# A change to a kernel

A Trainium2 kernel in raw Bass. Each change is traced through the code before it is run; then its result is given, and at the end why.

## The inputs

From the reference program:

~~~python
kernel_name = 'mk_cond_seq_d1_seqx_r4_a1ac83'
~~~

The reference program's inputs, by name, type and shape:

~~~text
x: float32 [8, 512, 256]
cond_1024: float32 [8, 256]
L0_cond_ln1_w: float32 [256]
L0_cond_ln1_b: float32 [256]
L0_cond_ln2_w: float32 [256]
L0_cond_ln2_b: float32 [256]
L0_cond_wq: float32 [256, 256]
L0_cond_bq: float32 [256]
L0_cond_wk: float32 [256, 256]
L0_cond_bk: float32 [256]
L0_cond_wv: float32 [256, 256]
L0_cond_bv: float32 [256]
L0_cond_wo: float32 [256, 256]
L0_cond_bo: float32 [256]
L0_cond_wt_attn: float32 [256, 512]
L0_cond_bt_attn: float32 [512]
L0_cond_wt_ffn: float32 [256, 512]
L0_cond_bt_ffn: float32 [512]
L0_cond_w1: float32 [256, 1024]
L0_cond_b1: float32 [1024]
L0_cond_w2: float32 [1024, 256]
L0_cond_b2: float32 [256]
~~~

## The kernel

This version passes the check below. Parts that the changes do not touch are left out, as marked.

~~~python
from contextlib import ExitStack
import concourse.bass as bass
from concourse import mybir
F32 = mybir.dt.float32
F32R = mybir.dt.float32r
ALU = mybir.AluOpType
ACT = mybir.ActivationFunctionType
AX = mybir.AxisListType
P = 128
N_HEADS = 16
EPS = 1e-5
def cond_transformer_block(nc, x, cond, ln1_w, ln1_b, ln2_w, ln2_b, wq, bq, wk, bk, wv, bv, wo, bo,
                           wt_attn, bt_attn, wt_ffn, bt_ffn, w1, b1, w2, b2, out):
    B, S, D = x.shape
    F = w1.shape[1]
    HD = D // N_HEADS
    T = S // P
    C = D // P
    FT = F // P
    G = 4
    UB = N_HEADS // G
    UNITS = B * UB
    TILES = G * T
    LAG = 2
    K_A = 4 * HD + 1
# ... lines 26 to 32 stand in the diff
        def sb(name, shape, dt=F32):
            return ctx.enter_context(nc.sbuf_tensor(name, shape, dt))
        def sem(name):
            return ctx.enter_context(nc.semaphore(name))
        resid = sb("resid", [P, B, T, D])
        wqkv = {}
# ... lines 39 to 42 left out
        q_stack = sb("q_stack", [P, UB, G, S], F32R)
        k_stack = sb("k_stack", [P, UB, G, S], F32R)
        probs = sb("probs", [P, 2, G, S])
        v_ones = sb("v_ones", [P, T, VH * N_HEADS + VW - VH])
        with nc.sbuf_tensor("xhat", [P, T, D], F32) as xhat:
            pass
        at_hi, at_lo = sb("at_hi", [P, C, S // 2], F32R), sb("at_lo", [P, C, S // 2], F32R)
        xm_hi, xm_lo = sb("xm_hi", [P, C, S], F32R), sb("xm_lo", [P, C, S], F32R)
        q_hi, q_lo = sb("q_hi", [P, S], F32R), sb("q_lo", [P, S])
        k_hi, k_lo = sb("k_hi", [P, S], F32R), sb("k_lo", [P, S])
# ... lines 53 to 55 left out
        bo_eff = sb("bo_eff", [P, B, D])
        b2_bc = sb("b2_bc", [P, D])
        ident = sb("ident", [P, P])
# ... lines 59 to 64 left out
        n_vec = 4 * C + C + 2 * 2 * C + FT
        vec_cols = sb("vec_cols", [P, n_vec + 2 * C])
        cond_cols = sb("cond_cols", [P, C, B])
        mod = sb("mod", [P, 2, 2 * C, B])
        gain = sb("gain", [P, 2, C, B])
        offs = sb("offs", [P, 2, C, B])
        offs_hi, offs_lo = sb("offs_hi", [P, C, B], F32R), sb("offs_lo", [P, C, B], F32R)
        qk_bias = sb("qk_bias", [P, 2 * C, B])
        v_bias = sb("v_bias", [P, C, B])
        b1_eff = sb("b1_eff", [P, FT, B])
        gain_now = sb("gain_now", [P, 2, C])
        qk_bias_now = sb("qk_bias_now", [P, 2 * C])
        b1_now = sb("b1_now", [P, 2, FT])
        w_raw = resid[:, 4:6, :, :].rearrange("p b t d -> p (b t) d").rearrange("p (n c) d -> p n c d", c=C)
        wt_raw = resid[:, 6:8, :, :].rearrange("p b t d -> p b (t d)").rearrange("p n (c f) -> p n c f", c=C)
        vec_rows, qk_rows, qk_rows_p = attn[0:n_vec, 0, 0:P], attn[0:2 * C, 1, 0:P], attn[0:2 * C, 2, 0:P]
        cond_rows = attn[0:B, 3, :]
        bo_bc = pv_sb[:, 0:D]
        probs_flat = probs[:, :, :, :].rearrange("p a g s -> p (a g s)")
        w1_raw = probs_flat[:, 0:C * F].rearrange("p (c f) -> p c f", c=C)
        w2_raw = probs_flat[:, C * F:C * F + FT * D].rearrange("p (f d) -> p f d", f=FT)
        h_full = probs[:, 0, :, :]
# ... lines 87 to 92 stand in the diff
        turn = ctx.enter_context(nc.psum_tensor("turn", [P, S], F32))
# ... lines 94 to 104 stand in the diff
        max_in = [sem("max_even_in"), sem("max_odd_in")]
        scores_ok, shifted_ok, pv_ok = sem("scores_ok"), sem("shifted_ok"), sem("pv_ok")
        max_turned, pv_turned = sem("max_turned"), sem("pv_turned")
        qk_mm, v_mm, x_turned, attn_turned, wo_mm = (sem("qk_mm"), sem("v_mm"), sem("x_turned"),
                                                     sem("attn_turned"), sem("wo_mm"))
        max_ok, m_lo_ok, qk_lo_ok, xm_lo_ok = sem("max_ok"), sem("m_lo_ok"), sem("qk_lo_ok"), sem("xm_lo_ok")
        recip_ok, attn_ok, at_lo_ok, x1_ok = sem("recip_ok"), sem("attn_ok"), sem("at_lo_ok"), sem("x1_ok")
        bn_ok, stats_ok, xhat_ok = sem("bn_ok"), sem("stats_ok"), sem("xhat_ok")
        gain_ok, qk_bias_ok, gain2_ok, b1_ok = sem("gain_ok"), sem("qk_bias_ok"), sem("gain2_ok"), sem("b1_ok")
        exp_ok, m_hi_ok, qk_ok, xm_hi_ok = sem("exp_ok"), sem("m_hi_ok"), sem("qk_ok"), sem("xm_hi_ok")
        pv_sb_ok, at_hi_ok, v_next_ok = sem("pv_sb_ok"), sem("at_hi_ok"), sem("v_next_ok")
        var_eps_ok, rstd_ok, resid_ok, v_ok = sem("var_eps_ok"), sem("rstd_ok"), sem("resid_ok"), sem("v_ok")
# ... lines 117 to 123 left out
        x_v = x.rearrange("b (p t) d -> p b (t d)", t=T)
        out_v = out.rearrange("b (p t) d -> p b (t d)", t=T)
        def live(n, end):
            return not isinstance(n, int) or 0 <= n < end
        def wait(eng, s, value):
            if not isinstance(value, int) or value > 0:
                eng.wait_ge(s, value)
# ... lines 131 to 143 left out
        at = {}
# ... lines 145 to 150 left out
        assert row == n_vec
        def by_head_in_unit(ap):
            return ap.rearrange("p (u h d) -> p u d h", u=2, h=G)
        def in_order(ap):
            return ap.rearrange("p (u d h) -> p u d h", u=2, h=G)
# ... lines 156 to 170 stand in the diff
                for g in range(UB):
                    u = UB * i + g + 1
                    slot, m = (g + 1) % UB, ((g + 1) % UB) // 2
                    if live(u, UNITS):
# ... lines 175 to 188 stand in the diff
                    for n, part in enumerate(parts):
                        sp.dma_start(stack[HD * n:HD * n + HD, slot, :, :].bitcast(F32),
                                     part[rows, :]).then_inc(stack_in[slot % 2], 16)
            def load_max(u, slot):
                wait(sp, m_lo_ok, u + 1)
                for n, part in enumerate((m_hi, m_lo)):
# ... lines 195 to 205 stand in the diff
        @block.gpsimd
        def _(pool):
            pool.memset(ident[:, :], 0.0).then_inc(ident_zero, 1)
            pool.wait_ge(ident_zero, 1)
            pool.affine_select(out=ident[:, :], in_=ident[:, :], compare_op=ALU.not_equal, fill=1.0, base=0,
# ... lines 211 to 219 left out
            def add_bias(b, bias, done):
                r = resid[:, one(b), :, :].rearrange("p b t d -> p (b t) d")
                pool.tensor_tensor(r, r, bias, ALU.add).then_inc(done, 1)
            def split_qk(b, n):
                hi, lo = ((q_hi, q_lo), (k_hi, k_lo))[n % 2]
                wait(pool, qk_ok, 4 * b + n + 1)
                pool.tensor_tensor(lo[:, :], lo[:, :], hi[:, :].bitcast(F32), ALU.subtract).then_inc(qk_lo_ok, 1)
            def place_values(b):
# ... lines 228 to 233 stand in the diff
                    one_each = rows[:, :, HD:VH].to_broadcast([P, N_HEADS, HD])
                    pool.tensor_tensor(rows[:, :, 0:HD], v, one_each, ALU.mult).then_inc(v_ok, 1)
            def add_bo(b):
# ... lines 237 to 248 stand in the diff
            pool.tensor_tensor(w1_lo[:, :, :], w1_raw, w1_hi[:, :, :].bitcast(F32), ALU.subtract).then_inc(mlp_lo_ok, 1)
            pool.tensor_tensor(w2_lo[:, :, :], w2_raw, w2_hi[:, :, :].bitcast(F32), ALU.subtract).then_inc(mlp_lo_ok, 1)
            def batch(i):
                if live(i + 1, B):
                    inverse_root(i + 1, stats_ok, var_eps_ok, rstd_ok)
                elif live(i, B):
                    wait(pool, xhat_ok, B)
# ... lines 256 to 268 left out
            def mlp(j, _):
                if live(j, B):
                    for f in range(FT):
# ... lines 272 to 277 left out
                        wait(pool, h_ok, n + 1)
                        wait(pool, w2_mm, n - HB + 1)
                        pool.tensor_tensor(h_lo[:, f % HB, :], h_full[:, f % HB, :],
                                           h_hi[:, f % HB, :].bitcast(F32), ALU.subtract).then_inc(h_lo_ok, 1)
            over_mlp_batches(pool, mlp)
# ... lines 283 to 299 stand in the diff
                u = UB * b + 2 * (n // 2)
# ... lines 301 to 309 stand in the diff
                wait(act, v_ok, T * b)
                act.copy(v_next[:, 2 * half:2 * half + 2, :],
                         work[:, :].rearrange("p (t d) -> p t d", t=2)).then_inc(v_next_ok, 1)
            def take_attn(b, half):
                wait(act, attn_turned, 2 * b + half + 1)
                act.copy(at_hi[:, :, :], work[:, :].rearrange("p (c s) -> p c s", c=C)).then_inc(at_hi_ok, 1)
# ... lines 316 to 319 left out
            def batch(i):
                for g in range(UB):
                    s = UB * i + g
                    for t in range(TILES):
                        kt, h = t // G, t % G
                        if live(s - LAG, UNITS):
                            u = s - LAG
                            wait(act, shifted_ok, TILES * u + t + 1)
                            if h == 0:
# ... lines 329 to 335 stand in the diff
                            wait(act, max_turned, s)
                            if live(s - 2, UNITS):
                                wait(act, max_in[g % 2], (16 * (s - 2 + 2 - g % 2)) if isinstance(s, int)
                                     else 64 * i + 16 * (g - g % 2))
                            act.copy(m_hi[:, :], turn[0:TILES, 0:P]).then_inc(m_hi_ok, 1)
# ... lines 341 to 363 stand in the diff
                                            by_head_in_unit(src[:, c, P * m:P * m + P]))
# ... lines 365 to 372 stand in the diff
            over_batches(act, batch)
            def take_y(j, c, par):
                wait(act, x2_turned, 2 * j + c + 1)
                wait(act, gain2_ok, j + 1)
                act.activation(ym[par][0][:, c, :], (turn, work)[c][:, :], ACT.Identity,
                               scale=gain_now[:, 1, c:c + 1]).then_inc(ym_hi_ok, 1)
# ... lines 379 to 406 left out
        def _(dve):
            def take_stats(b, tiles, bn):
                for t in tiles:
                    last = dve.bn_stats(stats[:, t, :], resid[:, one(b), t, :].rearrange("p b d -> p (b d)"))
                if T - 1 in tiles:
                    last.then_inc(bn, 1)
            def mean_variance(b, done):
                for t in range(T):
                    last = dve.bn_aggr(mean_var[:, t, :], stats[:, t, :])
                last.then_inc(done, 1)
            def normalise(b, tiles, root, turned, done):
                if 0 in tiles:
                    wait(dve, root, b + 1)
                    wait(dve, turned, 2 * b)
                for t in tiles:
                    last = dve.tensor_scalar(xhat[:, t, :], resid[:, one(b), t, :].rearrange("p b d -> p (b d)"),
                                             mean_var[:, t, 0:1], rstd[:, t:t + 1], ALU.subtract, ALU.mult)
                if T - 1 in tiles:
                    last.then_inc(done, 1)
            def columns(b):
                wait(dve, xm_lo_ok, 2 * b)
                wait(dve, xm_hi_ok, 2 * b)
                dve.tensor_copy(gain_now[:, 0, :, None], gain[:, 0, :, one(b)]).then_inc(gain_ok, 1)
# ... lines 430 to 438 stand in the diff
                dve.tensor_tensor(at_lo[:, :, :], work[:, :].rearrange("p (c s) -> p c s", c=C),
                                  at_hi[:, :, :].bitcast(F32), ALU.subtract).then_inc(at_lo_ok, 1)
            def take_x1(b, half):
                wait(dve, wo_mm, 2 * b + half + 1)
                wait(dve, resid_ok, b + 1)
                r = resid[:, one(b), 2 * half:2 * half + 2, :].rearrange("p b t d -> p (b t) d")
                dve.tensor_tensor(r, work[:, :].rearrange("p (t d) -> p t d", t=2), r, ALU.add).then_inc(x1_ok, 1)
# ... lines 446 to 449 left out
            def take_pv(u, unit, b):
                wait(dve, pv_turned, u + 1)
                tile = turn[:, :].rearrange("p (t h w) -> p t h w", t=T, w=VW)
                dve.reciprocal(recip[:, :, :], tile[:, :, :, HD]).then_inc(recip_ok, 1)
                wait(dve, recip_ok, u + 1)
                if unit == 0:
                    wait(dve, attn_turned, 2 * b)
# ... lines 457 to 503 stand in the diff
                            last = dve.tensor_tensor(in_order(lo[:, c, k]), by_head_in_unit(src[:, c, k]),
                                                     in_order(hi[:, c, k]), ALU.subtract)
# ... lines 506 to 529 stand in the diff
                    for t in range(TILES):
                        if live(s, UNITS):
                            wait(dve, scores_ok, TILES * s + t + 1)
                            if t == 0:
# ... lines 534 to 539 stand in the diff
                            take_pv(s - 3, (g + 1) % UB, i if g == 3 else i - 1)
                        if live(i + 1, B):
                            if (g, t) == (0, 2):
                                wait(dve, x_in[1], 16)
                                if not isinstance(i, int) or i > 0:
                                    wait(dve, x_in[2], 16)
                            if g == 0 and t in (2, 3, 4, 6):
                                take_stats(i + 1, ((2, 3, 4, 6).index(t),), bn_ok)
                            if (g, t) == (0, 7):
                                wait(dve, bn_ok, i + 2)
                                columns(i + 1)
                                mean_variance(i + 1, stats_ok)
                            if g == 0 and t >= TILES - T:
# ... lines 553 to 565 stand in the diff
                wait(dve, ym_hi_ok, 2 * j)
                dve.tensor_copy(gain_now[:, 1, :, None], gain[:, 1, :, one(j)]).then_inc(gain2_ok, 1)
                wait(dve, h_ok, FT * (j - 1))
                dve.tensor_copy(b1_now[:, par, :, None], b1_eff[:, :, one(j)]).then_inc(b1_ok, 1)
            def take_y(j, c, par):
# ... lines 571 to 602 left out
        def _(pe):
            TERMS = ((0, 0), (0, 1), (1, 0))
            def product(dst, lhs, rhs):
                n = len(lhs) * len(TERMS)
                k = 0
                for left, right in zip(lhs, rhs):
                    for a, b in TERMS:
                        last = pe.matmul(dst, left[a], right[b], start=(k == 0), stop=(k == n - 1))
                        k += 1
                return last
            def parts(pair, *index):
# ... lines 614 to 628 stand in the diff
                    k = P * (2 * half + t)
                    last = product(work[:, D * t:D * t + D], [parts(xm, ALL, c, slice(k, k + P)) for c in range(C)],
                                   [parts(wqkv["v"], ALL, c, ALL) for c in range(C)])
                last.then_inc(v_mm, 1)
            def turn_attn(b, half):
                wait(pe, attn_ok, UB * (b + 1))
                for c in range(C):
                    for t in range(2):
                        k = P * (2 * c + t)
                        last = pe.transpose(work[:, k:k + P], attn[:, 2 * half + t, P * c:P * c + P], ident[:, :])
# ... lines 639 to 668 left out
            def batch(i):
                for g in range(UB):
                    s = UB * i + g
                    for t in range(TILES):
# ... lines 673 to 681 left out
                        if live(s - LAG, UNITS):
                            u, slot = s - LAG, (g + LAG) % UB
                            if t == 0:
                                wait(pe, max_in[slot % 2], 32 * (u // 2 + 1) if isinstance(u, int)
                                     else 64 * i + 32 * (g // 2))
                            wait(pe, exp_ok, TILES * u + t - 1)
# ... lines 688 to 694 stand in the diff
                        if t == 2 and live(s - 3, UNITS):
                            sum_values(s - 3, (g + 1) % UB, T - 1, i if g == 3 else i - 1)
                        if t in (6, 10, 14) and live(s - LAG, UNITS):
# ... lines 698 to 748 stand in the diff
            pe.wait_ge(rows_perm, 1)
            pe.transpose(turn[:, 0:n_vec], vec_rows, ident[0:n_vec, 0:n_vec])
            pe.transpose(turn[:, n_vec:n_vec + 2 * C], qk_rows_p, ident[0:2 * C, 0:2 * C])
            for c in range(C):
                last = pe.transpose(turn[:, 64 + B * c:64 + B * c + B], attn[0:B, 3, P * c:P * c + P],
# ... lines 754 to 803 stand in the diff
                wait(pe, ym_lo_ok, 2 * j - 1 + c)
                for t in range(T):
                    last = pe.transpose((turn, work)[c][:, P * t:P * t + P], xhat[:, t, P * c:P * c + P],
                                        ident[:, :])
                last.then_inc(x2_turned, 1)
# ... lines 809 to 859 left out
~~~

## The check

Each version is built for the chip and then run in the instruction-level simulator with its race detector on. The run must end, and the outputs must be finite and agree with the reference within bounds. A version can fail by a data race, a semaphore race, a deadlock, NaN or inf, wrong values, a read of memory that it has not written, or a refusal by the build. The simulator fills memory that was never written with NaN and refuses most reads of bytes that still belong to an earlier tile.

## Change 1, to the kernel above

~~~diff
--- before.py
+++ after.py
@@ -26,7 +26,7 @@
     K_B = K_A + 2
     VH = HD + 1
     VW = 32
-    TV = 8
+    TV = 12
     HB = 4
     assert S == 512 and D == 256 and HD == 16 and F == 1024
     with ExitStack() as ctx:
@@ -87,6 +87,7 @@
         h_hi = q_stack[:, 0, :, :]
         h_lo = q_stack[:, 1, :, :]
         ym = [(xm_hi[:, :, :], xm_lo[:, :, :]), (k_stack[:, 0, 0:C, :], k_stack[:, 1, 0:C, :])]
+        VB, MOD = FT * B, FT * B + C * B
         scores = [ctx.enter_context(nc.psum_tensor(f"scores{n}", [P, S], F32)) for n in range(3)]
         shifted = [ctx.enter_context(nc.psum_tensor(f"shifted{n}", [P, S], F32)) for n in range(2)]
         pv = ctx.enter_context(nc.psum_tensor("pv", [P, S], F32))
@@ -94,11 +95,12 @@
         work = ctx.enter_context(nc.psum_tensor("work", [P, S], F32))
         sums = [shifted, (scores[2], pv)]
         x_in = [sem("x0_in"), sem("x1_in"), sem("x4_in")]
-        vec_in, cond_in, wt_in, raw_in = sem("vec_in"), sem("cond_in"), sem("wt_in"), sem("raw_in")
+        vec_in, cond_in = sem("vec_in"), sem("cond_in")
+        wt_in, raw_in, raw_vo_in = [sem("wt_attn_in"), sem("wt_ffn_in")], sem("raw_qk_in"), sem("raw_vo_in")
         mlp_in, bc_in, qk_rows_in = sem("mlp_in"), sem("bc_in"), sem("qk_rows_in")
         ident_zero, ident_ok, consts_ok = sem("ident_zero"), sem("ident_ok"), sem("consts_ok")
         rows_turned, cols_ok, mod_mm, mod_step = sem("rows_turned"), sem("cols_ok"), sem("mod_mm"), sem("mod_step")
-        rows_perm = sem("rows_perm")
+        rows_perm, v_ones_ok = sem("rows_perm"), sem("v_ones_ok")
         bias_mm, bias_ok, u_mm, u_ok = sem("bias_mm"), sem("bias_ok"), sem("u_mm"), sem("u_ok")
         w_hi_ok, w_lo_ok, mlp_hi_ok, mlp_lo_ok = sem("w_hi_ok"), sem("w_lo_ok"), sem("mlp_hi_ok"), sem("mlp_lo_ok")
         stack_in = [sem("stack_even_in"), sem("stack_odd_in")]
@@ -156,15 +158,19 @@
         block = ctx.enter_context(nc.Block())
         @block.sync
         def _(sp):
+            sp.dma_start(resid[:, 0, :, :], x_v[:, 0, :].rearrange("p (t d) -> p t d", t=T)).then_inc(x_in[0], 16)
             sp.dma_start(cond_rows, cond).then_inc(cond_in, 16)
             for name, v, n in vectors:
                 sp.dma_start(attn[at[name]:at[name] + n, 0, 0:P],
                              v.rearrange("(n p) -> n p", p=P)).then_inc(vec_in, 16)
             sp.dma_start(attn[0:C, 1, 0:P], bq.rearrange("(n p) -> n p", p=P)).then_inc(qk_rows_in, 16)
             sp.dma_start(attn[C:2 * C, 1, 0:P], bk.rearrange("(n p) -> n p", p=P)).then_inc(qk_rows_in, 16)
-            sp.dma_start(resid[:, 0, :, :], x_v[:, 0, :].rearrange("p (t d) -> p t d", t=T)).then_inc(x_in[0], 16)
-            for n, w in enumerate((wq, wk, wv, wo)):
-                sp.dma_start(w_raw[:, n, :, :], w.rearrange("(c p) f -> p c f", p=P)).then_inc(raw_in, 16)
+            for n, w in ((2, wv), (3, wo)):
+                sp.dma_start(w_raw[:, n, :, :], w.rearrange("(c p) f -> p c f", p=P)).then_inc(raw_vo_in, 16)
+            sp.dma_start(bo_bc, bo.rearrange("(a d) -> a d", a=1).to_broadcast([P, D])).then_inc(bc_in, 16)
+            sp.dma_start(b2_bc[:, :], b2.rearrange("(a d) -> a d", a=1).to_broadcast([P, D])).then_inc(bc_in, 16)
+            sp.dma_start(w1_raw, w1.rearrange("(c p) f -> p c f", p=P)).then_inc(mlp_in, 16)
+            sp.dma_start(w2_raw, w2.rearrange("(f p) d -> p f d", p=P)).then_inc(mlp_in, 16)
             sp.dma_start(resid[:, 1:4, :, :],
                          x_v[:, 1:4, :].rearrange("p b (t d) -> p b t d", t=T)).then_inc(x_in[1], 16)
             def batch(i):
@@ -175,14 +181,18 @@
                         load_stacks(u, slot, i if g + 1 < UB else i + 1, m)
                     if live(u - 2, UNITS):
                         load_max(u - 2, (g - 1) % UB)
+                    if isinstance(i, int) and (i, g) == (0, 2):
+                        sp.wait_ge(bias_ok, 2)
+                        sp.wait_ge(u_ok, B + 1)
+                        sp.wait_ge(w_lo_ok, 4)
+                        sp.dma_start(resid[:, 4:B, :, :],
+                                     x_v[:, 4:B, :].rearrange("p b (t d) -> p b t d", t=T)).then_inc(x_in[2], 16)
             def load_stacks(u, slot, b, m):
                 split, freed = 4 * b + 2 * m + 2, TILES * (u - UB + 1)
                 if not isinstance(u, int):
                     split, freed = sp.to_reg(split), sp.to_reg(freed)
                 wait(sp, qk_lo_ok, split)
                 wait(sp, shifted_ok, freed)
-                if isinstance(u, int) and u < UB:
-                    wait(sp, consts_ok, 1)
                 rows = slice(64 * (slot % 2), 64 * (slot % 2) + 64)
                 qh, kh = q_hi[:, :].bitcast(F32), k_hi[:, :].bitcast(F32)
                 for stack, parts in ((q_stack, (qh, qh, q_lo, q_lo)), (k_stack, (kh, k_lo, kh, k_lo))):
@@ -195,11 +205,6 @@
                     sp.dma_start(q_stack[K_A + n:K_A + n + 1, slot, :, :].bitcast(F32),
                                  part[:, :].bitcast(F32)).then_inc(max_in[slot % 2], 16)
             load_stacks(0, 0, 0, 0)
-            sp.wait_ge(bias_ok, 3)
-            sp.wait_ge(u_ok, B + 1)
-            sp.wait_ge(w_lo_ok, 4)
-            sp.dma_start(resid[:, 4:B, :, :],
-                         x_v[:, 4:B, :].rearrange("p b (t d) -> p b t d", t=T)).then_inc(x_in[2], 16)
             over_batches(sp, batch)
         def one(i):
             return slice(i, i + 1) if isinstance(i, int) else bass.ds(i, 1)
@@ -228,6 +233,8 @@
                 for kt in range(T):
                     if kt % 2 == 0:
                         wait(pool, v_next_ok, 2 * b + kt // 2 + 1)
+                        if isinstance(b, int) and b == 0:
+                            wait(pool, v_ones_ok, 1)
                     wait(pool, pv_ok, T * (UB * b - 1) + kt + 1)
                     v = v_next[:, kt, :].rearrange("p (h d) -> p h d", d=HD)
                     rows = v_ones[:, kt, 0:VH * N_HEADS].rearrange("p (h w) -> p h w", w=VH)
@@ -237,12 +244,9 @@
                 add_bias(b, bo_eff[:, one(b), :].to_broadcast([P, T, D]), resid_ok)
             def add_b2(b):
                 add_bias(b, b2_bc[:, None, :].to_broadcast([P, T, D]), resid2_ok)
-            pool.memset(k_stack[64:96, :, :, :].bitcast(F32), 1.0).then_inc(ident_zero, 1)
-            pool.memset(q_stack[64:65, :, :, :].bitcast(F32), 0.0)
-            pool.wait_ge(ident_zero, 3)
-            pool.memset(k_stack[64:65, :, :, :].bitcast(F32), 0.0).then_inc(consts_ok, 1)
-            pool.wait_ge(consts_ok, 1)
+            pool.memset(k_stack[64:64 + K_B - K_A + 1, :, :, :].bitcast(F32), 1.0)
             inverse_root(0, stats_ok, var_eps_ok, rstd_ok)
+            pool.memset(q_stack[64:65, :, :, :].bitcast(F32), 0.0).then_inc(consts_ok, 1)
             split_qk(0, 0)
             split_qk(0, 1)
             pool.wait_ge(mlp_hi_ok, 2)
@@ -283,17 +287,14 @@
         @block.scalar
         def _(act):
             for n, w in enumerate((wt_attn, wt_ffn)):
-                act.dma_start(wt_raw[:, n, :, :], w.rearrange("(c p) f -> p c f", p=P)).then_inc(wt_in, 16)
-            act.dma_start(bo_bc, bo.rearrange("(a d) -> a d", a=1).to_broadcast([P, D])).then_inc(bc_in, 16)
-            act.dma_start(b2_bc[:, :], b2.rearrange("(a d) -> a d", a=1).to_broadcast([P, D])).then_inc(bc_in, 16)
-            act.dma_start(w1_raw, w1.rearrange("(c p) f -> p c f", p=P)).then_inc(mlp_in, 16)
-            act.dma_start(w2_raw, w2.rearrange("(f p) d -> p f d", p=P)).then_inc(mlp_in, 16)
-            def take_x(b, c):
+                act.dma_start(wt_raw[:, n, :, :], w.rearrange("(c p) f -> p c f", p=P)).then_inc(wt_in[n], 16)
+                act.dma_start(w_raw[:, n, :, :], (wq, wk)[n].rearrange("(c p) f -> p c f", p=P)).then_inc(raw_in, 16)
+            def take_x(b, c, bank=work):
                 wait(act, x_turned, 2 * b + c + 1)
                 wait(act, gain_ok, b + 1)
-                act.activation(xm_hi[:, c, :], work[:, :], ACT.Identity,
+                act.activation(xm_hi[:, c, :], bank[:, :], ACT.Identity,
                                scale=gain_now[:, 0, c:c + 1]).then_inc(xm_hi_ok, 1)
-            def take_qk(b, n):
+            def take_qk(b, n, bank=work):
                 wait(act, qk_mm, 4 * b + n + 1)
                 wait(act, qk_bias_ok, b + 1)
                 k = C * (n % 2) + n // 2
@@ -301,9 +302,9 @@
                 done = 128 * (u // 2) if isinstance(u, int) else 256 * b + 128 * (n // 2)
                 wait(act, stack_in[0], done)
                 wait(act, stack_in[1], done)
-                act.activation((q_hi, k_hi)[n % 2][:, :], work[:, :], ACT.Identity,
+                act.activation((q_hi, k_hi)[n % 2][:, :], bank[:, :], ACT.Identity,
                                bias=qk_bias_now[:, k:k + 1])
-                act.activation((q_lo, k_lo)[n % 2][:, :], work[:, :], ACT.Identity,
+                act.activation((q_lo, k_lo)[n % 2][:, :], bank[:, :], ACT.Identity,
                                bias=qk_bias_now[:, k:k + 1]).then_inc(qk_ok, 1)
             def take_v(b, half):
                 wait(act, v_mm, 2 * b + half + 1)
@@ -329,7 +330,7 @@
                                 wait(act, pv_ok, T * u + kt - 1)
                                 if isinstance(u, int) and u == 0 and kt < 2:
                                     wait(act, mlp_lo_ok, 2)
-                                    wait(act, bias_ok, 3)
+                                    wait(act, bias_ok, 2)
                             act.activation(probs[:, kt % 2, h, :], shifted[t % 2][:, :], ACT.Exp,
                                            scale=float(HD) ** -0.5).then_inc(exp_ok, 1)
                         if t == 3 and live(s - 1, UNITS):
@@ -341,23 +342,20 @@
                         if t == 3 and live(s - 3, UNITS):
                             take_pv(s - 3)
                         if live(i, B):
-                            if (g, t) in ((0, 6), (0, 10)):
-                                take_qk(i, 2 + (t == 10))
-                            if (g, t) in ((0, 14), (1, 2)):
-                                take_v(i, int(t == 2))
+                            if (g, t) in ((0, 4), (0, 8)):
+                                take_qk(i, 2 + (t == 8))
+                            if (g, t) in ((0, 12), (1, 0)):
+                                take_v(i, int(t == 0))
                         if live(i + 1, B):
-                            if (g, t) in ((1, 6), (1, 10)):
-                                take_x(i + 1, int(t == 10))
-                            if (g, t) in ((2, 6), (2, 10)):
-                                take_qk(i + 1, int(t == 10))
-                        if live(i - 1, B) and (g, t) in ((2, 14), (3, 6)):
-                            take_attn(i - 1, int(t == 6))
-            for c in range(C):
-                take_x(0, c)
-            for n, name in enumerate("qkvo"):
-                act.wait_ge(raw_in, 16 * (4))
-                src, dst = w_raw[:, n, :, :], wqkv[name][0][:, :, :]
-                if name in "qk":
+                            if (g, t) in ((1, 4), (1, 8)):
+                                take_x(i + 1, int(t == 8))
+                            if (g, t) in ((2, 8), (2, 12)):
+                                take_qk(i + 1, int(t == 12))
+                        if live(i - 1, B) and (g, t) in ((3, 0), (3, 8)):
+                            take_attn(i - 1, int(t == 8))
+            def weight_hi(n):
+                src, dst = w_raw[:, n, :, :], wqkv["qkvo"[n]][0][:, :, :]
+                if n < 2:
                     for c in range(C):
                         for m in range(2):
                             last = act.copy(in_order(dst[:, c, P * m:P * m + P]),
@@ -365,8 +363,16 @@
                 else:
                     last = act.copy(dst, src)
                 last.then_inc(w_hi_ok, 1)
-            for n in range(2):
-                take_qk(0, n)
+            act.wait_ge(raw_in, 32)
+            weight_hi(0)
+            weight_hi(1)
+            take_x(0, 0)
+            take_x(0, 1, shifted[0])
+            act.wait_ge(raw_vo_in, 32)
+            weight_hi(2)
+            weight_hi(3)
+            take_qk(0, 0)
+            take_qk(0, 1, shifted[1])
             act.wait_ge(mlp_in, 32)
             act.copy(w1_hi[:, :, :], w1_raw).then_inc(mlp_hi_ok, 1)
             act.copy(w2_hi[:, :, :], w2_raw).then_inc(mlp_hi_ok, 1)
@@ -430,9 +436,9 @@
             def bias_columns(b):
                 wait(dve, qk_ok, 4 * b)
                 dve.tensor_copy(qk_bias_now[:, :, None], qk_bias[:, :, one(b)]).then_inc(qk_bias_ok, 1)
-            def take_x(b, c):
+            def take_x(b, c, bank=work):
                 wait(dve, xm_hi_ok, 2 * b + c + 1)
-                dve.scalar_tensor_tensor(xm_lo[:, c, :], work[:, :], gain_now[:, 0, c:c + 1],
+                dve.scalar_tensor_tensor(xm_lo[:, c, :], bank[:, :], gain_now[:, 0, c:c + 1],
                                          xm_hi[:, c, :].bitcast(F32), ALU.mult, ALU.subtract).then_inc(xm_lo_ok, 1)
             def take_attn(b, half):
                 wait(dve, at_hi_ok, 2 * b + half + 1)
@@ -457,47 +463,35 @@
                 dve.tensor_tensor(attn[:, :, unit * G * HD:(unit + 1) * G * HD].rearrange(
                     "p t (h d) -> p t h d", d=HD), tile[:, :, :, 0:HD],
                     recip[:, :, :, None].to_broadcast([P, T, G, HD]), ALU.mult).then_inc(attn_ok, 1)
-            dve.wait_ge(x_in[0], 16)
-            take_stats(0, range(T), bn_ok)
-            dve.wait_ge(bn_ok, 1)
-            mean_variance(0, stats_ok)
-            normalise(0, range(T), rstd_ok, x_turned, xhat_ok)
-            dve.wait_ge(qk_rows_in, 32)
-            dve.tensor_copy(in_order(qk_rows_p), by_head_in_unit(qk_rows)).then_inc(rows_perm, 1)
-            dve.wait_ge(rows_turned, 1)
-            dve.tensor_copy(vec_cols[:, :], turn[:, 0:n_vec + 2 * C]).then_inc(cols_ok, 1)
-            dve.tensor_copy(cond_cols[:, :, :].rearrange("p c b -> p (c b)"), turn[:, 64:64 + C * B]).then_inc(cols_ok, 1)
-            dve.wait_ge(mod_mm, 1)
-            dve.wait_ge(cols_ok, 2)
-            dve.tensor_tensor(mod[:, :, :, :].rearrange("p n c b -> p (n c) b"),
-                              scores[0][:, 0:4 * C * B].rearrange("p (n b) -> p n b", b=B),
-                              vec_cols[:, at["bt_attn"]:at["bt_attn"] + 4 * C, None].to_broadcast([P, 4 * C, B]),
-                              ALU.add).then_inc(mod_step, 1)
-            dve.wait_ge(mod_step, 1)
-            dve.tensor_scalar(mod[:, :, C:2 * C, :], mod[:, :, C:2 * C, :], 1.0, None, ALU.add).then_inc(mod_step, 1)
-            dve.wait_ge(mod_step, 2)
-            for n, (w, b) in enumerate((("ln1_w", "ln1_b"), ("ln2_w", "ln2_b"))):
-                dve.tensor_tensor(gain[:, n, :, :], mod[:, n, C:2 * C, :],
-                                  vec_cols[:, at[w]:at[w] + C, None].to_broadcast([P, C, B]),
-                                  ALU.mult).then_inc(mod_step, 1)
-            for n, (w, b) in enumerate((("ln1_w", "ln1_b"), ("ln2_w", "ln2_b"))):
-                dve.tensor_tensor(offs[:, n, :, :], mod[:, n, C:2 * C, :],
-                                  vec_cols[:, at[b]:at[b] + C, None].to_broadcast([P, C, B]),
-                                  ALU.mult).then_inc(mod_step, 1)
-            dve.wait_ge(mod_step, 6)
-            dve.tensor_tensor(offs[:, :, :, :], offs[:, :, :, :], mod[:, :, 0:C, :], ALU.add).then_inc(mod_step, 1)
-            dve.wait_ge(mod_step, 7)
-            dve.tensor_copy(offs_hi[:, :, :], offs[:, 0, :, :]).then_inc(mod_step, 1)
-            dve.wait_ge(mod_step, 8)
-            dve.tensor_tensor(offs_lo[:, :, :], offs[:, 0, :, :], offs_hi[:, :, :].bitcast(F32),
-                              ALU.subtract).then_inc(mod_step, 1)
-            columns(0)
-            for c in range(C):
-                take_x(0, c)
-            for n, name in enumerate("qkvo"):
+            def modulation(n, bank, col, mm):
+                step = 7 * n
+                bt, w, b = (("bt_attn", "ln1_w", "ln1_b"), ("bt_ffn", "ln2_w", "ln2_b"))[n]
+                def column(name, count):
+                    return vec_cols[:, at[name]:at[name] + count, None].to_broadcast([P, count, B])
+                dve.wait_ge(mod_mm, mm)
+                dve.tensor_tensor(mod[:, n, :, :], bank[:, col:col + 2 * C * B].rearrange("p (n b) -> p n b", b=B),
+                                  column(bt, 2 * C), ALU.add).then_inc(mod_step, 1)
+                dve.wait_ge(mod_step, step + 1)
+                dve.tensor_scalar(mod[:, n, C:2 * C, :], mod[:, n, C:2 * C, :], 1.0, None,
+                                  ALU.add).then_inc(mod_step, 1)
+                dve.wait_ge(mod_step, step + 2)
+                dve.tensor_tensor(gain[:, n, :, :], mod[:, n, C:2 * C, :], column(w, C), ALU.mult).then_inc(mod_step, 1)
+                dve.tensor_tensor(offs[:, n, :, :], mod[:, n, C:2 * C, :], column(b, C), ALU.mult).then_inc(mod_step, 1)
+                dve.wait_ge(mod_step, step + 4)
+                if n == 0:
+                    columns(0)
+                dve.tensor_tensor(offs[:, n, :, :], offs[:, n, :, :], mod[:, n, 0:C, :], ALU.add).then_inc(mod_step, 1)
+                dve.wait_ge(mod_step, step + 5)
+                if n == 0:
+                    dve.tensor_copy(offs_hi[:, :, :], offs[:, 0, :, :]).then_inc(mod_step, 1)
+                    dve.wait_ge(mod_step, step + 6)
+                    dve.tensor_tensor(offs_lo[:, :, :], offs[:, 0, :, :], offs_hi[:, :, :].bitcast(F32),
+                                      ALU.subtract).then_inc(mod_step, 1)
+            def weight_lo(n):
                 dve.wait_ge(w_hi_ok, n + 1)
-                src, hi, lo = w_raw[:, n, :, :], wqkv[name][0][:, :, :].bitcast(F32), wqkv[name][1][:, :, :]
-                if name in "qk":
+                src = w_raw[:, n, :, :]
+                hi, lo = wqkv["qkvo"[n]][0][:, :, :].bitcast(F32), wqkv["qkvo"[n]][1][:, :, :]
+                if n < 2:
                     for c in range(C):
                         for m in range(2):
                             k = slice(P * m, P * m + P)
@@ -506,24 +500,46 @@
                 else:
                     last = dve.tensor_tensor(lo, src, hi, ALU.subtract)
                 last.then_inc(w_lo_ok, 1)
+            def take_u(b):
+                if b == 0:
+                    dve.wait_ge(bc_in, 32)
+                dve.wait_ge(u_mm, b + 1)
+                dve.tensor_tensor(bo_eff[:, b, :], shifted[b % 2][:, 0:D], bo_bc, ALU.add).then_inc(u_ok, 1)
+            def take_b1():
+                dve.wait_ge(bias_mm, 3)
+                dve.tensor_tensor(b1_eff[:, :, :], pv[:, 0:FT * B].rearrange("p (n b) -> p n b", b=B),
+                                  vec_cols[:, at["b1"]:at["b1"] + FT, None].to_broadcast([P, FT, B]),
+                                  ALU.add).then_inc(bias_ok, 1)
+            dve.memset(v_ones[:, :, :], 1.0).then_inc(v_ones_ok, 1)
+            dve.wait_ge(x_in[0], 16)
+            take_stats(0, range(T), bn_ok)
+            dve.wait_ge(bn_ok, 1)
+            mean_variance(0, stats_ok)
+            dve.wait_ge(qk_rows_in, 32)
+            dve.tensor_copy(in_order(qk_rows_p), by_head_in_unit(qk_rows)).then_inc(rows_perm, 1)
+            dve.wait_ge(rows_turned, 1)
+            dve.tensor_copy(vec_cols[:, :], turn[:, 0:n_vec + 2 * C]).then_inc(cols_ok, 1)
+            dve.tensor_copy(cond_cols[:, :, :].rearrange("p c b -> p (c b)"), turn[:, 64:64 + C * B]).then_inc(cols_ok, 1)
+            normalise(0, range(T), rstd_ok, x_turned, xhat_ok)
+            dve.wait_ge(cols_ok, 2)
+            modulation(0, scores[0], 0, 1)
+            weight_lo(0)
+            weight_lo(1)
+            take_x(0, 0)
+            take_x(0, 1, shifted[0])
             dve.wait_ge(bias_mm, 1)
             dve.tensor_tensor(qk_bias[:, :, :], scores[1][:, 0:2 * C * B].rearrange("p (n b) -> p n b", b=B),
                               vec_cols[:, n_vec:n_vec + 2 * C, None].to_broadcast([P, 2 * C, B]),
                               ALU.add).then_inc(bias_ok, 1)
-            dve.tensor_tensor(v_bias[:, :, :], scores[1][:, 2 * C * B:3 * C * B].rearrange("p (n b) -> p n b", b=B),
+            dve.wait_ge(bias_ok, 1)
+            bias_columns(0)
+            weight_lo(2)
+            weight_lo(3)
+            dve.wait_ge(bias_mm, 2)
+            dve.tensor_tensor(v_bias[:, :, :], pv[:, VB:VB + C * B].rearrange("p (n b) -> p n b", b=B),
                               vec_cols[:, at["bv"]:at["bv"] + C, None].to_broadcast([P, C, B]),
                               ALU.add).then_inc(u_ok, 1)
-            dve.wait_ge(bias_ok, 1)
-            bias_columns(0)
-            dve.memset(v_ones[:, :, :], 1.0).then_inc(bias_ok, 1)
-            dve.wait_ge(bc_in, 32)
-            for b in range(B):
-                dve.wait_ge(u_mm, b + 1)
-                dve.tensor_tensor(bo_eff[:, b, :], shifted[b % 2][:, 0:D], bo_bc, ALU.add).then_inc(u_ok, 1)
-            dve.wait_ge(bias_mm, 2)
-            dve.tensor_tensor(b1_eff[:, :, :], pv[:, 0:FT * B].rearrange("p (n b) -> p n b", b=B),
-                              vec_cols[:, at["b1"]:at["b1"] + FT, None].to_broadcast([P, FT, B]),
-                              ALU.add).then_inc(bias_ok, 1)
+            modulation(1, pv, MOD, 2)
             def batch(i):
                 for g in range(UB):
                     s = UB * i + g
@@ -534,6 +550,11 @@
                                 wait(dve, max_turned, s - 1)
                             dve.tensor_reduce(neg_max[:, g % 2, t:t + 1], scores[(TILES * g + t) % 3][:, :], AX.X, ALU.max,
                                               negate=True).then_inc(max_ok, 1)
+                        if isinstance(i, int) and i == 0:
+                            if s <= 1 and t % 2 == 0 and 1 <= (TILES * g + t) // 2 <= B:
+                                take_u((TILES * g + t) // 2 - 1)
+                            if (g, t) == (1, 3):
+                                take_b1()
                         if t == 5 and live(s - 1, UNITS):
                             take_max(s - 1)
                         if t == TV + 1 and live(s - 3, UNITS):
@@ -553,13 +574,13 @@
                                 normalise(i + 1, (t - TILES + T,), rstd_ok, x_turned, xhat_ok)
                             if (g, t) == (1, 0):
                                 bias_columns(i + 1)
-                            if (g, t) in ((1, 7), (1, 11)):
-                                take_x(i + 1, int(t == 11))
+                            if (g, t) in ((1, 5), (1, 9)):
+                                take_x(i + 1, int(t == 9))
                         if live(i - 1, B):
-                            if (g, t) in ((2, 15), (3, 7)):
-                                take_attn(i - 1, int(t == 7))
-                            if (g, t) in ((3, 3), (3, 11)):
-                                take_x1(i - 1, int(t == 11))
+                            if (g, t) in ((3, 1), (3, 9)):
+                                take_attn(i - 1, int(t == 9))
+                            if (g, t) in ((3, 5), (3, 13)):
+                                take_x1(i - 1, int(t == 13))
             over_batches(dve, batch)
             def columns2(j, par):
                 wait(dve, ym_lo_ok, 2 * j)
@@ -614,15 +635,15 @@
                 return [p[index] for p in pair]
             ALL = slice(None)
             xm, am = (xm_hi, xm_lo), (at_hi, at_lo)
-            def turn_x(b, c):
+            def turn_x(b, c, bank=work):
                 wait(pe, xhat_ok, b + 1)
                 for t in range(T):
-                    last = pe.transpose(work[:, P * t:P * t + P], xhat[:, t, P * c:P * c + P], ident[:, :])
+                    last = pe.transpose(bank[:, P * t:P * t + P], xhat[:, t, P * c:P * c + P], ident[:, :])
                 last.then_inc(x_turned, 1)
-            def project_qk(b, n):
+            def project_qk(b, n, bank=work):
                 w = wqkv["qk"[n % 2]]
                 m = n // 2
-                product(work[:, :], [parts(w, ALL, c, slice(P * m, P * m + P)) for c in range(C)],
+                product(bank[:, :], [parts(w, ALL, c, slice(P * m, P * m + P)) for c in range(C)],
                         [parts(xm, ALL, c, ALL) for c in range(C)]).then_inc(qk_mm, 1)
             def project_v(b, half):
                 for t in range(2):
@@ -688,7 +709,17 @@
                             kt, h = t // G, t % G
                             pe.matmul(shifted[t % 2][:, :], k_stack[0:K_B, slot, h, P * kt:P * kt + P],
                                       q_stack[0:K_B, slot, h, :], start=True, stop=True).then_inc(shifted_ok, 1)
-                        if t % G == 2:
+                        if isinstance(i, int) and i == 0:
+                            if g == 0 and t % 2 == 1:
+                                value_bias(t // 2)
+                            if (g, t) == (1, 1):
+                                hidden_bias()
+                            if (g, t) == (1, TILES - 1):
+                                pe.wait_ge(u_ok, B + 1)
+                                pe.wait_ge(bias_ok, 2)
+                            if (g, t) == (0, 12):
+                                pe.wait_ge(w_lo_ok, 4)
+                        if t % G == 0:
                             project(i, g, t)
                         if t == 2 and live(s - 1, UNITS):
                             turn_max(s - 1, (g + 1) % 2)
@@ -698,51 +729,65 @@
                             sum_values(s - LAG, (g + LAG) % UB, (t - 6) // G, i if g >= LAG else i - 1)
                         if t == TV and live(s - 3, UNITS):
                             turn_pv(s - 3)
+                        if (g, t) == (3, TILES - 1) and live(i - 1, B):
+                            wait(pe, x1_ok, 2 * i)
+            def value_bias(b):
+                pe.wait_ge(u_ok, max(1, b))
+                for c in range(C):
+                    last = pe.matmul(shifted[b % 2][:, 0:D], v_bias[:, c, b:b + 1].to_broadcast([P, P]),
+                                     w_raw[:, 3, c, :], start=(c == 0), stop=(c == C - 1))
+                last.then_inc(u_mm, 1)
+            def hidden_bias():
+                pe.wait_ge(mlp_in, 32)
+                pe.wait_ge(mod_step, 12)
+                for m in range(FT):
+                    for c in range(C):
+                        last = pe.matmul(pv[:, B * m:B * m + B], w1_raw[:, c, P * m:P * m + P], offs[:, 1, c, :],
+                                         start=(c == 0), stop=(c == C - 1))
+                last.then_inc(bias_mm, 1)
             def project(i, g, t):
                 if live(i, B):
-                    if (g, t) == (0, 6):
+                    if (g, t) == (0, 4):
                         wait(pe, qk_ok, 4 * i + 2)
                         project_qk(i, 2)
-                    if (g, t) == (0, 10):
+                    if (g, t) == (0, 8):
                         wait(pe, qk_ok, 4 * i + 3)
                         project_qk(i, 3)
-                    if (g, t) == (0, 14):
+                    if (g, t) == (0, 12):
                         wait(pe, qk_ok, 4 * i + 4)
                         project_v(i, 0)
-                    if (g, t) == (1, 2):
+                    if (g, t) == (1, 0):
                         wait(pe, v_next_ok, 2 * i + 1)
                         project_v(i, 1)
                 if live(i + 1, B):
-                    if (g, t) == (1, 6):
+                    if (g, t) == (1, 4):
                         wait(pe, v_next_ok, 2 * i + 2)
                         turn_x(i + 1, 0)
-                    if (g, t) == (1, 10):
+                    if (g, t) == (1, 8):
                         wait(pe, xm_lo_ok, 2 * i + 3)
                         turn_x(i + 1, 1)
-                    if (g, t) == (2, 6):
+                    if (g, t) == (2, 8):
                         wait(pe, xm_lo_ok, 2 * i + 4)
                         project_qk(i + 1, 0)
-                    if (g, t) == (2, 10):
+                    if (g, t) == (2, 12):
                         wait(pe, qk_ok, 4 * i + 5)
                         project_qk(i + 1, 1)
                 if live(i - 1, B):
-                    if (g, t) == (2, 14):
+                    if (g, t) == (3, 0):
                         if live(i + 1, B):
                             wait(pe, qk_ok, 4 * i + 6)
                         else:
                             wait(pe, v_next_ok, 2 * B)
                         turn_attn(i - 1, 0)
-                    if (g, t) == (3, 2):
+                    if (g, t) == (3, 4):
                         wait(pe, at_lo_ok, 2 * i - 1)
                         project_out(i - 1, 0)
-                    if (g, t) == (3, 6):
+                    if (g, t) == (3, 8):
                         wait(pe, x1_ok, 2 * i - 1)
                         turn_attn(i - 1, 1)
-                    if (g, t) == (3, 10):
+                    if (g, t) == (3, 12):
                         wait(pe, at_lo_ok, 2 * i)
                         project_out(i - 1, 1)
-                    if (g, t) == (3, 14):
-                        wait(pe, x1_ok, 2 * i)
             pe.wait_ge(ident_ok, 1)
             pe.wait_ge(cond_in, 16)
             pe.wait_ge(vec_in, 16 * len(vectors))
@@ -754,50 +799,40 @@
                                     ident[0:B, 0:B])
             last.then_inc(rows_turned, 1)
             pe.wait_ge(cols_ok, 2)
-            pe.wait_ge(wt_in, 32)
-            for n in range(2):
+            def modulation(n, bank, col):
+                pe.wait_ge(wt_in[n], 16)
                 for m in range(2 * C):
                     for c in range(C):
-                        k = B * (2 * C * n + m)
-                        last = pe.matmul(scores[0][:, k:k + B], wt_raw[:, n, c, P * m:P * m + P], cond_cols[:, c, :],
+                        k = col + B * m
+                        last = pe.matmul(bank[:, k:k + B], wt_raw[:, n, c, P * m:P * m + P], cond_cols[:, c, :],
                                          start=(c == 0), stop=(c == C - 1))
-            last.then_inc(mod_mm, 1)
+                last.then_inc(mod_mm, 1)
+            modulation(0, scores[0], 0)
             turn_x(0, 0)
-            pe.wait_ge(xm_lo_ok, 1)
-            turn_x(0, 1)
-            pe.wait_ge(mod_step, 9)
+            turn_x(0, 1, shifted[0])
+            pe.wait_ge(mod_step, 7)
             pe.wait_ge(w_lo_ok, 2)
             for n in range(2):
                 for m in range(C):
                     k = B * (C * n + m)
-                    product(scores[1][:, k:k + B], [parts(wqkv["qk"[n]], ALL, c, slice(P * m, P * m + P))
-                                                    for c in range(C)],
-                            [parts((offs_hi, offs_lo), ALL, c, ALL) for c in range(C)])
-            for m in range(C):
-                for c in range(C):
-                    k = B * (2 * C + m)
-                    last = pe.matmul(scores[1][:, k:k + B], w_raw[:, 2, c, P * m:P * m + P], offs[:, 0, c, :],
-                                     start=(c == 0), stop=(c == C - 1))
+                    last = product(scores[1][:, k:k + B], [parts(wqkv["qk"[n]], ALL, c, slice(P * m, P * m + P))
+                                                           for c in range(C)],
+                                   [parts((offs_hi, offs_lo), ALL, c, ALL) for c in range(C)])
             last.then_inc(bias_mm, 1)
             pe.wait_ge(xm_lo_ok, 2)
             project_qk(0, 0)
-            pe.wait_ge(qk_ok, 1)
-            project_qk(0, 1)
-            for b in range(B):
-                wait(pe, u_ok, max(1, b))
+            project_qk(0, 1, shifted[1])
+            pe.wait_ge(raw_vo_in, 32)
+            for m in range(C):
                 for c in range(C):
-                    last = pe.matmul(shifted[b % 2][:, 0:D], v_bias[:, c, b:b + 1].to_broadcast([P, P]),
-                                     w_raw[:, 3, c, :], start=(c == 0), stop=(c == C - 1))
-                last.then_inc(u_mm, 1)
-            pe.wait_ge(mlp_in, 32)
-            for m in range(FT):
-                for c in range(C):
-                    last = pe.matmul(pv[:, B * m:B * m + B], w1_raw[:, c, P * m:P * m + P], offs[:, 1, c, :],
+                    k = VB + B * m
+                    last = pe.matmul(pv[:, k:k + B], w_raw[:, 2, c, P * m:P * m + P], offs[:, 0, c, :],
                                      start=(c == 0), stop=(c == C - 1))
             last.then_inc(bias_mm, 1)
-            pe.wait_ge(bias_ok, 3)
-            pe.wait_ge(u_ok, B + 1)
-            pe.wait_ge(w_lo_ok, 4)
+            modulation(1, pv, MOD)
+            pe.wait_ge(bias_ok, 1)
+            pe.wait_ge(qk_ok, 2)
+            pe.wait_ge(consts_ok, 1)
             over_batches(pe, batch)
             def turn_y(j, c):
                 wait(pe, xhat2_ok, j + 1)
~~~

### Trace

1. Hunks in order.
- `TV` 8 to 12.
- New `VB, MOD`: column offsets in `pv`.
- Semaphores: `wt_in` split in two, `raw_vo_in` and `v_ones_ok` added.
- SP prologue: x0 first; wv, wo, bo, b2, w1, w2 loads issued here.
- SP batch: the `resid[:, 4:B]` load moves to (0, 2) and waits `bias_ok` 2.
- `load_stacks` loses its `consts_ok` wait.
- Pool `place_values` waits `v_ones_ok`.
- Pool memsets of `k_stack` and `q_stack` rewritten.
- ACT: loads wt, wq, wk; `bank` argument; `bias_ok` 3 to 2; steps shifted by 2; new prologue order.
- DVE: `bank` argument; `modulation`, `weight_lo`, `take_u`, `take_b1`; steps shifted.
- PE: `bank` argument; `value_bias`, `hidden_bias` inside batch 0; `project` at `t % G == 0`; `x1_ok` wait at (3, 15); new prologue.

2. Constants. T=4, C=2, FT=8, UB=4, TILES=16, K_A=65, K_B=67. `wt_raw` uses `resid[:, 6:8]`, so B is at least 8. `value_bias(t // 2)` for odd t gives b=0..7, which fits B=8. Then VB=64 and MOD=80. In `pv`, b1 takes columns 0:64, v bias 64:80, modulation 80:112, all disjoint and under 512.

3. Pool memsets. The new line writes `k_stack[64:67]` with 1.0, since 64+67-65+1=67. Row 64 of k is now 1.0 instead of 0. Row 64 of `q_stack` is still set to 0.0, so that row adds 0 to the product over `0:K_B`. Rows 65 and 66 of k stay 1.0 against the two max rows of q. The k memset carries no increment; `consts_ok` sits on the later q memset, and PE waits `consts_ok` 1 before `over_batches`. Does that cover the k memset? The Trainium skill, "GPSIMD Engine Reference", gives completion when all eight cores are done, each core taking instructions in turn; both memsets start at partition 64, within one core's 16. That covers it on the chip; how the detector counts it is not printed. `inverse_root` between them is left out.

4. Removed `wait(sp, consts_ok, 1)`. `load_stacks` writes rows `HD*n : HD*n+HD` for four parts, rows 0:64. The memsets touch rows 64 to 66 of k and row 64 of q. `load_max` writes q rows 65, 66. No bytes are shared.

5. `ident_zero`. The removed block waited for 3, so one more increment lies in the omitted lines 211 to 219; what waits on it there is not printed.

6. Counts. `mod_step`: modulation 0 gives 1+1+2+1+1+1=7, matching `pe.wait_ge(mod_step, 7)`. Modulation 1 starts at step 7 and ends at 12, matching `hidden_bias`. `bias_mm`: 1 for q/k bias, 2 for v bias, 3 for hidden. `bias_ok`: 1 for `qk_bias`, 2 for `take_b1`. `u_ok`: 1 for `v_bias`, then 8 from `take_u`, total 9 = B+1. `raw_in`, `raw_vo_in`, `mlp_in`, `bc_in` are each waited at the full 32; `wt_in[n]` at 16 with one DMA each.

7. Prologue cycle check. ACT: `weight_hi(0,1)`, then `take_x(0,0)` needs `gain_ok` from `columns(0)` in DVE modulation 0, whose only wait on another engine is `mod_mm` 1. DVE `take_x` then gives `xm_lo_ok` 2, PE projects, ACT `take_qk` needs `qk_bias_ok`, given before `weight_lo(2)`. PE ends on `bias_ok` 1, `qk_ok` 2. Every wait has an earlier producer.

8. `pv` bank in the prologue. PE writes columns 64:80 and increments `bias_mm` to 2. It then runs `modulation(1, pv, MOD)`, whose only wait is `pe.wait_ge(wt_in[n], 16)`, and writes `pv[:, 80:112]` in 8 matmuls. DVE runs `dve.wait_ge(bias_mm, 2)` and reads `pv[:, VB:VB + C * B]`, columns 64:80, into `v_bias`. Is that read ordered against the modulation matmuls? DVE's `mod_mm` 2 wait comes after it, inside `modulation(1, pv, MOD, 2)`. Earlier DVE waits are `w_hi_ok` 3 and 4, from ACT copies placed before `take_qk`, which carry no later PE progress. PE waits on no `u_ok` before the modulation. `pv` is [128, 512] fp32, 2 KiB per partition, one bank, and both accesses span all 128 partitions. The Trainium skill, "PSUM — Partial Sum Buffer", states that two engines on one bank and quadrant collide even on disjoint columns. A PE write and a DVE read of one bank are unordered on every schedule: a PSUM bank conflict. The passing code read `v_bias` and `qk_bias` from `scores[1]` only after the last matmul into it.

9. `shifted` banks. `turn_x(0,1,shifted[0])` is read by ACT then DVE (`xm_hi_ok`), and PE waits `xm_lo_ok` 2 later. `shifted[1]` is read by `take_qk(0,1)`, closed by `qk_ok` 2. `value_bias(0)` waits `u_ok` 1; b=2 waits 2, meaning `take_u(0)` has left `shifted[0]`; b=7 waits 7, so `take_u(5)` is done. `take_u` runs at global tiles 2, 4, ..., 16, the last at (1, 0). The first shifted matmul at g=2 follows `u_ok` 9 at (1, 15).

10. Loop cycle between scores and `take_u`. DVE `take_u(0)` at t=2 needs `value_bias(0)` at PE t=1, which needs only `u_ok` 1. PE t=5 needs `take_u(0)`, which needs `scores_ok` 3, already issued. PE t=15 needs `take_u(5)` at DVE t=12. No cycle in the printed lines; the scores wait in lines 673 to 681 is left out.

11. `hidden_bias` writes `pv[:, 0:64]` after `mod_step` 12, so DVE's reads of columns 64:112 are done. `take_b1` waits `bias_mm` 3. `sum_values` first runs at g=2, after `bias_ok` 2. Exp into `probs` waits `bias_ok` 2, which follows the reads of `w1_raw`.

12. Overwrite of `w_raw` and `wt_raw` by x4..x7. `u_ok` 9 covers wo, `w_lo_ok` 4 the hi/lo copies, `bias_ok` 2 follows modulation 1 through `mod_step` 12. `u_ok` 9 and `bias_ok` 2 arrive in g=1 and depend on stacks 0 and 1, issued earlier. DVE waits `x_in[2]` only from i=1.

13. Shifted `work` chain. Each PE step keeps its wait, with ACT at the same t and DVE at t+1. (0,12) waits `w_lo_ok` 4 before `project_v`. `x1_ok` 2i at (3,15) follows DVE `take_x1` at (3,13). With TV=12, `take_pv` at t=13 fills `attn_ok` 4i at g=2, before `turn_attn` at (3,0). `turn` is next written by `turn_max` at t=2; its guard is left out.

14. Weighing. The one definite fault is step 8: the `v_bias` read and `modulation(1, pv, MOD)` share bank `pv` with no order, in the prologue. The uncounted k memset of step 3 is a lesser possibility of the same kind. The forecast is a data race, reported as a PSUM bank conflict.

Verdict before the run: it fails with a data race (chance of passing: 20 in 100).

### Result

The version failed with a data race.

~~~text
RaceCondition: Serialization hazard (Pool instruction with Q7 core 0 writing SBUF partitions 64-79 then Pool instruction with Q7 core 4 writing SBUF partitions 64-79): the earlier instruction is Pool instruction #10 and engine Pool is only synchronized with Pool instructions through #9 when the current instruction issues; two Q7 cores both reading, or both writing, the same 16 SBUF partitions at the same time can corrupt data and hang the Pool engine (seen on trn2 hardware). Make the Pool engine wait for the earlier instruction's completion before it issues the current one.
Earlier instruction:
I-272 :  PL Memset wait:S[ident_zero]>=2 out=[dt.float32@k_stack_set+524288:[[8192, 3], [1, 8192]]] mode=Const constant=1065353216 
Current instruction:
I-274 :  PL TensorTensor wait:S[stats_ok]>=1 out=[dt.float32@rstd_set:[[4, 128], [1, 4]]] in=[dt.float32@mean_var_set+1:[[8, 128], [2, 4]], dt.float32@eps_set:[[4, 128], [1, 4]]] op=AluOpType.add  update:S[var_eps_ok]++1
~~~

## Trying a fix

Pool instruction #10, the `k_stack` memset I-272, starts at partition 64, so Q7 core 0 writes partitions 64-79. I-274, the add into `rstd` from `inverse_root`, starts at partition 0, so core 4 writes them. Pool is synchronized only through #9: `stats_ok` comes from DVE and proves nothing about the memset. The change removed `pool.wait_ge(consts_ok, 1)` between them. The `q_stack` memset, now after `inverse_root`, repeats the slip on both sides, against `inverse_root` and `split_qk`. The repair must put both memsets first and wait for completion. They share core 0; one wait on the later memset serves both, and covers `split_qk`. Step 8's separate `pv` collision remains: DVE's `v_bias` read must also wait for `mod_mm` 2.

~~~diff
--- before.py
+++ after.py
@@ -246,6 +246,7 @@
                 add_bias(b, b2_bc[:, None, :].to_broadcast([P, T, D]), resid2_ok)
             pool.memset(k_stack[64:64 + K_B - K_A + 1, :, :, :].bitcast(F32), 1.0)
+            pool.memset(q_stack[64:65, :, :, :].bitcast(F32), 0.0).then_inc(consts_ok, 1)
+            pool.wait_ge(consts_ok, 1)
             inverse_root(0, stats_ok, var_eps_ok, rstd_ok)
-            pool.memset(q_stack[64:65, :, :, :].bitcast(F32), 0.0).then_inc(consts_ok, 1)
             split_qk(0, 0)
             split_qk(0, 1)
@@ -537,4 +538,5 @@
             weight_lo(3)
             dve.wait_ge(bias_mm, 2)
+            dve.wait_ge(mod_mm, 2)
             dve.tensor_tensor(v_bias[:, :, :], pv[:, VB:VB + C * B].rearrange("p (n b) -> p n b", b=B),
                               vec_cols[:, at["bv"]:at["bv"] + C, None].to_broadcast([P, C, B]),
~~~

Both memsets finish before any Pool instruction that starts at partition 0. The passing kernel likewise let one later `consts_ok` cover an uncounted memset. PE still needs `consts_ok` 1. PE reaches `mod_mm` 2 after only `wt_in[1]`, so the new DVE wait adds no cycle, and `v_bias` is read after the last prologue write to `pv`. The main risk is another fault hidden behind this one, in lines left out. Chance of passing: 70 in 100.

The patched version passed the check.

The run confirms the patch as a whole, not on a chip; neither hunk ran alone, and `mod_mm` answers no reported message. The Pool hunk cures the fault but gives up placing the `q_stack` memset after `inverse_root`. "The repair must put both memsets first" is too strong: a completion wait after the `k_stack` memset, and one on each side of a `q_stack` memset left in its place, would also separate the cores. "before any Pool instruction that starts at partition 0" is false: `pool.memset(ident[:, :], 0.0)` comes earlier. The slip against `inverse_root` rested on left-out lines; "after only `wt_in[1]`" holds from `bias_mm` 2 on.

## Why change 1 failed

The deciding rule comes from the message: two Q7 cores must not both read, or both write, the same 16 partitions at once, even in different tensors. The cores are counted from an operand's start partition. On trn2 such overlap has been seen to corrupt data and hang the engine, as the message says; whether these two meet depends on timing. Before the change, the deleted wait held back every core's share of `inverse_root`.

The trace in hindsight. The trace's outcome, a failure by a data race, was reached by a wrong cause. Step 8 decided it: the `pv` conflict holds in the code, but the run stopped on the Pool pair, and no run reported that conflict.

Step 14 is false in "The one definite fault is step 8": the Pool hazard is a second one. Its forecast "reported as a PSUM bank conflict" is false too: the message names a serialization hazard in SBUF.

Step 3 saw that the memset "carries no increment" but tested it only against PE's wait, stopped at the left-out `inverse_root`, and cited the GPSIMD page without its warning on consecutive Pool instructions. No step listed the deleted `pool.wait_ge(consts_ok, 1)`.

Step 5's doubt is answered in part: the memset in the message waits on `ident_zero` 2. Steps 10 and 13 rested in part on left-out lines. The counts of steps 2 and 6 hold.

To carry over. When a change moves a Pool instruction or removes a wait between Pool instructions, count the Q7 cores from each operand's start partition. Where different cores of two instructions would both read, or both write, the same 16 partitions, check that a completion wait or an explicit drain separates the two, even where they touch different tensors.
